# A change to a kernel

A Trainium2 kernel in raw Bass. Each change is traced through the code before it is run; then its result is given, and at the end why.

## The inputs

From the reference program:

~~~python
kernel_name = 'mk_adaln_d1_jaxref_r8_7e01bd'
~~~

The reference program's inputs, by name, type and shape:

~~~text
L0_attn_x: float32 [16, 256, 256]
L0_attn_w_qkv: float32 [768, 256]
L0_attn_b_qkv: float32 [768]
L0_attn_w_o: float32 [256, 256]
L0_attn_b_o: float32 [256]
L0_ffn_router_w: float32 [8, 256]
L0_ffn_gate_w: float32 [8, 512, 256]
L0_ffn_up_w: float32 [8, 512, 256]
L0_ffn_down_w: float32 [8, 256, 512]
L0_c: float32 [16, 256]
L0_wmod: float32 [256, 1536]
~~~

## The kernel

This version passes the check below. Parts that the changes do not touch are left out, as marked.

~~~python
from contextlib import ExitStack
import concourse.bass as bass
from concourse import mybir
F32 = mybir.dt.float32
F16 = mybir.dt.float16
ALU = mybir.AluOpType
ACT = mybir.ActivationFunctionType
AX = mybir.AxisListType
P = 128
B, S, D = 16, 256, 256
H, HD = 16, 16
E, I = 8, 512
KD = D // P
TT = S // P
NT = B * TT
# ... lines 16 to 20 left out
XS = 16.0
WS = 256.0
QS = XS / HD ** 0.5
SS = XS * XS
MAXK = 256.0
VW = 32
STACK = 3 * HD
# ... lines 28 to 30 left out
NB = B * S // TB
# ... lines 32 to 35 left out
GU_SCALE = XS * WS
WPIECE = 2 * KD * P
STAGED = 2 * KD * I + IJ * D
class Batch:
    def __init__(self, half, par):
        self.half, self.par = half, par
        self.n = 2 * half + par
    def at(self, d):
        p = self.par + d
        return Batch(self.half + p // 2, p % 2)
    @property
    def real(self):
        return not isinstance(self.n, int) or 0 <= self.n < B
def wait(engine, sem, value):
    if isinstance(value, int) and value <= 0:
        return
    engine.wait_ge(sem, value)
def adaln_block(nc, x, wqkv_t, bqkv_p, wo_t, b_o, router_t, gate_t, up_t, down_t, c_t, wmod, out):
    with ExitStack() as ctx:
        def sb(name, shape, dt=F32):
            return ctx.enter_context(nc.sbuf_tensor(name, shape, dt))
        def sem(name):
            return ctx.enter_context(nc.semaphore(name))
        bank = ctx.enter_context(nc.psum_tensor("bank", [P, 8, 512], F32))
        acc = sb("acc", [P, NT, D])
        h2h = sb("h2h", [P, KD, B * S], F16)
        h2l = sb("h2l", [P, KD, B * S], F16)
# ... lines 63 to 70 left out
        bias_p = sb("bias_p", [P, 6])
        bias_s = sb("bias_s", [P, 6])
        bo_bc = sb("bo_bc", [P, D])
        silu_c = sb("silu_c", [P, KD, B])
        tanh_c = sb("tanh_c", [P, KD, B])
        modv = sb("modv", [P, 4, KD, B])
        gate_r = sb("gate_r", [B, 2, D])
# ... lines 78 to 80 left out
        xa = sb("xa", [P, 2, TT, D])
# ... lines 82 to 124 left out
        before = sb("before", [P, TT, E, E])
        ties = sb("ties", [P, TT, E, E])
        cum = sb("cum", [P, TT, E])
        gate_s, gate_m = xn2[0:B, :, :], h2T[0:B, :, :]
# ... lines 129 to 154 left out
        wmod32 = accf[:, o_mod:o_qkv].rearrange("p (k n) -> p k n", k=KD)
        wq32 = accf[:, o_qkv:o_wo].rearrange("p (k n) -> p k n", k=KD)
        wo32 = accf[:, o_wo:o_r].rearrange("p (k n) -> p k n", k=KD)
        wr32 = accf[:, o_r:o_c].rearrange("p (k n) -> p k n", k=KD)
        c32 = accf[:, o_c:o_c + KD * B].rearrange("p (k n) -> p k n", k=KD)
        staged_gu = staged[:, 0:2 * KD * I].rearrange("p (g n) -> p g n", g=2 * KD)
        staged_dn = staged[:, 2 * KD * I:STAGED]
        q_d = nc.dram_tensor("q_scratch", [2, 2, D, S], F16, kind="Internal").ap()
        k_d = nc.dram_tensor("k_scratch", [2, 2, D, S], F16, kind="Internal").ap()
        x1_d = nc.dram_tensor("residual", [B, S, D], F32, kind="Internal").ap()
        gates_d = nc.dram_tensor("gates_scratch", [2, B, D], F32, kind="Internal").ap()
        names = """c_in wmod_in wqkv_in wo_in bias_in bo_in bias_s_ready ident_ready tanhc_ready siluc_ready mod_done
            modv_ready gr_ready gates_ready gates_out wsplit_h wsplit_l consts_ready pow_ready
            ga_in scr_written st1_ready halves1_ready parts1_ready mv1_ready ve1_ready rs1_ready xn1_ready t1_done hT_ready hh_ready hl_ready
            qp_done q32_ready qh_ready ql_ready kp_done k32_ready kh_ready kl_ready vp_done v_ready
            sc_done max_done nmt_done nm_ready scT_done exp_done pv_done au_ready tn_done rec_ready at_ready
            ta_done aT_ready ah_ready al_ready op_done proj_ready gated_ready x1_ready
            st2_ready halves2_ready parts2_ready mv2_ready ve2_ready rs2_ready xn2_ready t2_done h2T_ready h2h_ready h2l_ready
            rt_done lmax_ready lsh_ready pexp_ready rsum_ready prec_ready rp_ready before_ready ties_ready
            tied_ready joined_ready weighed_ready cum_ready w_ready
            gu_in dn_in wgu_h wgu_l wdn_h wdn_l gu_done th_ready sg_ready hf_ready hidh_ready hidl_ready
            y_done acc_ready gb_in fin_mul fin_add out_done
            gue_done the_ready sge_ready hfe_ready hideh_ready hidel_ready ye_done x1f_in last_in last_mul last_add""".split()
        s = {n: sem(n) for n in names}
        x_in = [sem(f"x_in{p}") for p in range(2)]
# ... lines 180 to 189 left out
        def run_stage_one(engine, iteration, between={}):
            for n in range(-3, 4):
                if n in between:
                    between[n]()
                iteration(Batch(n // 2, n % 2))
            with engine.Fori(2, (B - 2) // 2) as half:
                iteration(Batch(half, 0))
                iteration(Batch(half, 1))
            for n in range(B - 2, B + 2):
                if n in between:
                    between[n]()
                iteration(Batch(n // 2, n % 2))
# ... lines 202 to 207 left out
            with engine.Fori(0, LATE - 1) as e:
                middle(e)
                step(e, NB - 1, 1, before=(e, NB - 2), refill_gu=True)
                step(e + 1, 0, 0, before=(e, NB - 1), refill_dn=True)
            middle(LATE - 1)
            step(LATE - 1, NB - 1, 1, before=(LATE - 1, NB - 2))
            drain(LATE - 1, NB - 1, 1)
# ... lines 215 to 224 stand in the diff
            def load_expert(e):
                for g, w in enumerate((gate_t, up_t)):
                    sp.dma_start(staged_gu[:, g * KD:(g + 1) * KD, :],
                                 w[bass.ds(e, 1)].rearrange("a (k p) i -> p (a k) i", p=P)).then_inc(s["gu_in"], 16)
                sp.dma_start(staged_dn.rearrange("p (j d) -> p j d", j=IJ),
                             down_t[bass.ds(e, 1)].rearrange("a (j p) d -> p (a j) d", p=P)).then_inc(s["dn_in"], 16)
            def store_gates():
                wait(sp, s["gates_ready"], 2)
                sp.dma_start(gates_d.rearrange("g b d -> b g d"), gate_r[:, :, :]).then_inc(s["gates_out"], 16)
            def load_first():
                wait(sp, s["consts_ready"], 4)
# ... lines 236 to 245 stand in the diff
                    wait(sp, s["ql_ready"], n.n + 1)
                    for part, src in enumerate((qh, ql)):
                        sp.dma_start(q_d[n.par, part].rearrange("(k p) s -> p k s", p=P), src[:, :, :]).then_inc(s["scr_written"], 16)
                if c.real:
                    wait(sp, x1_out[c.par], 16 * c.half)
                    wait(sp, s["xn2_ready"], TT * c.n - TT)
                    sp.dma_start(xr[:, c.par, :, :],
                                 x[bass.ds(c.n, 1)].rearrange("a (t p) d -> p (a t) d", p=P)).then_inc(xr_in[c.par], 16)
# ... lines 254 to 257 left out
                if n.real:
                    wait(sp, s["kh_ready"], n.n + 1)
                    wait(sp, s["kl_ready"], n.n + 1)
                    for part, src in enumerate((kh, kl)):
# ... lines 262 to 264 left out
                    for odd in range(2):
                        for r, (qpart, kpart) in enumerate(((0, 0), (0, 1), (1, 0))):
# ... lines 267 to 270 left out
                if o.real:
                    wait(sp, s["x1_ready"], o.n + 1)
                    sp.dma_start(x1_d[bass.ds(o.n, 1)].rearrange("a (t p) d -> p (a t) d", p=P),
                                 xr[:, o.par, :, :]).then_inc(x1_out[o.par], 16)
                if c.real:
                    if isinstance(c.n, int) and c.n == 0:
                        wait(sp, s["gates_out"], 16)
                    wait(sp, s["gated_ready"], c.n)
                    sp.dma_start(ga_bc[:, :], gates_d[0, bass.ds(c.n, 1), :].rearrange("a d -> (a d)").partition_broadcast(P)).then_inc(s["ga_in"], 16)
# ... lines 280 to 285 left out
            run_stage_one(sp, iteration, {-1: load_first, 0: store_gates, 1: lambda: load_next(1), B - 2: lambda: load_next(2)})
            with sp.Fori(EARLY + 1, E) as e:
                load_next(e)
            for p in range(2):
                wait(sp, x1_out[p], 16 * B // 2)
            def finish(blk):
                sp.dma_start(gb_bc[:, :, :].rearrange("p b d -> p (b d)"),
                             gates_d[1, bass.ds(2 * blk, 2), :].rearrange("b d -> (b d)").partition_broadcast(P)).then_inc(s["gb_in"], 16)
                sp.dma_start(x1f, x1_d[bass.ds(2 * blk, 2)].rearrange("b (t p) d -> p (b t) d", p=P)).then_inc(s["x1f_in"], 16)
                wait(sp, s["fin_add"], blk + 1)
                sp.dma_start(out[bass.ds(2 * blk, 2)].rearrange("b (t p) d -> p (b t) d", p=P),
# ... lines 297 to 309 left out
        def _(pool):
            pool.memset(ident[:, :], 0.0).then_inc(s["ident_ready"], 1)
            pool.wait_ge(s["ident_ready"], 1)
            pool.affine_select(out=ident[:, :], in_=ident[:, :], compare_op=ALU.not_equal, fill=1.0, base=0,
                               pattern=[[-1, P]], channel_multiplier=1).then_inc(s["ident_ready"], 1)
            pool.memset(halfpow[:, :], -0.5).then_inc(s["pow_ready"], 1)
            pool.memset(eps[:, :], EPS).then_inc(s["pow_ready"], 1)
            pool.wait_ge(s["pow_ready"], 2)
            pool.memset(earlier[:, :, :], 1.0).then_inc(s["consts_ready"], 1)
            pool.wait_ge(s["consts_ready"], 1)
            pool.affine_select(out=earlier[:, :, :], in_=earlier[:, :, :], compare_op=ALU.is_gt, fill=0.0, base=0,
                               pattern=[[1, E], [-1, E]], channel_multiplier=0).then_inc(s["consts_ready"], 1)
# ... lines 322 to 328 stand in the diff
                for q in range(CLEARED):
                    pool.memset(acc[:, q * NT // CLEARED:(q + 1) * NT // CLEARED, :].rearrange("p t d -> p (t d)"), 0.0).then_inc(s["acc_ready"], 1)
            def inverse_deviation(mv, ve, rs, mv_sem, ve_sem, rs_sem, n):
                pool.wait_ge(s[mv_sem], TT * (n + 1))
                pool.tensor_tensor(ve[:, :], mv[:, :, 1], eps[:, :], ALU.add).then_inc(s[ve_sem], 1)
                pool.wait_ge(s[ve_sem], n + 1)
                pool.tensor_tensor(rs[:, :], ve[:, :], halfpow[:, :], ALU.pow).then_inc(s[rs_sem], 1)
            def hidden_low(a, i):
# ... lines 337 to 340 left out
            def iteration(c):
# ... lines 342 to 360 left out
                if o.real:
                    wait(pool, s["proj_ready"], o.n + 1)
                    wait(pool, s["ga_in"], 16 * (o.n + 1))
                    pool.tensor_tensor(proj[:, :, :], proj[:, :, :], ga_bc[:, :].unsqueeze(1).to_broadcast([P, TT, D]),
                                       ALU.mult).then_inc(s["gated_ready"], 1)
# ... lines 366 to 368 left out
                    pool.tensor_tensor(tile, tile, proj[:, :, :], ALU.add).then_inc(s["x1_ready"], 1)
# ... lines 370 to 377 left out
            def finish(blk):
# ... lines 379 to 381 left out
                for b in range(2):
                    pool.tensor_tensor(fin[:, TT * b:TT * (b + 1), :], acc[:, bass.ds(BT * blk + TT * b, TT), :],
                                       gb_bc[:, b, :].unsqueeze(1).to_broadcast([P, TT, D]), ALU.mult).then_inc(s["fin_mul"], 1)
                pool.wait_ge(s["x1f_in"], 16 * (blk + 1))
                pool.wait_ge(s["fin_mul"], 2 * (blk + 1))
                pool.tensor_tensor(fin, fin, x1f, ALU.add).then_inc(s["fin_add"], 1)
# ... lines 388 to 391 left out
        def _(act):
            act.wait_ge(s["c_in"], 16)
            act.activation(tanh_c[:, :, :], c32, ACT.Tanh, scale=0.5).then_inc(s["tanhc_ready"], 1)
            act.wait_ge(s["wqkv_in"], 16)
            act.activation(wq_h[:, :, :], wq32, ACT.Copy, scale=WS).then_inc(s["wsplit_h"], 1)
            act.wait_ge(s["wo_in"], 32)
            act.activation(wo_h[:, :, :], wo32, ACT.Copy, scale=WS).then_inc(s["wsplit_h"], 1)
            act.activation(wr_h[:, :, :], wr32, ACT.Copy, scale=WS).then_inc(s["wsplit_h"], 1)
            def modulated(dst, src, norm, n, done):
                for k in range(KD):
                    act.activation(dst[:, k, :], src[:, k, :], ACT.Identity, scale=modv[:, 2 * norm + 1, k, bass.ds(n, 1)],
                                   bias=modv[:, 2 * norm, k, bass.ds(n, 1)]).then_inc(s[done], 1)
            def split_gu(place, j):
                act.activation(gu_h[:, place, j, :].rearrange("p (g m) -> p g m", g=2 * KD), staged_gu[:, :, j * P:(j + 1) * P],
                               ACT.Copy, scale=WS).then_inc(s["wgu_h"], 1)
            def split_dn(place, e):
                act.wait_ge(s["dn_in"], 16 * (e + 1))
                act.activation(dn_h[:, place, :, :].rearrange("p j d -> p (j d)"), staged_dn, ACT.Copy, scale=WS).then_inc(s["wdn_h"], 1)
            def first_late(j):
                if j == 0:
                    act.wait_ge(s["gu_in"], 32 * (EARLY + 1))
                    act.wait_ge(s["gue_done"], CHUNKS * (B - 1) + IJ)
                split_gu(0, j)
            def tanh_piece(c, a, i):
                if a.real:
                    wait(act, s["gue_done"], CHUNKS * a.n + i + 1)
                    wait(act, s["sge_ready"], CHUNKS * a.n + i)
                    act.activation(th_e[:, :], bank[:, early_bank(c, i), 0:S], ACT.Tanh, scale=0.5 / GU_SCALE).then_inc(s["the_ready"], 1)
# ... lines 420 to 424 left out
            def iteration(c):
                n, o, a = c.at(1), c.at(-1), c.at(-2)
                misc = [bank[:, 6 + i, :].rearrange("p (k s) -> p k s", k=2) for i in range(2)]
                def exponentials(pair):
                    if c.real:
# ... lines 430 to 433 left out
                        act.activation(prob[:, pair // 2 % 2, r:r + 2, :, :].rearrange("p a b c -> p (a b c)"),
                                       bank[:, r:r + 2, :].rearrange("p a b -> p (a b)"),
                                       ACT.Exp, scale=1.0 / SS).then_inc(s["exp_done"], 1)
                def sums(half):
                    if c.real:
                        wait(act, s["pv_done"], GROUPS * c.n + 2 * (half + 1))
                        wait(act, s["tn_done"], TT * c.n)
                        act.activation(au[:, 2 * half:2 * half + 2, :].rearrange("p g s -> p (g s)"), bank[:, 4, :],
                                       ACT.Copy).then_inc(s["au_ready"], 1)
                if isinstance(c.n, int) and c.n == B + 1:
# ... lines 444 to 450 left out
                    act.wait_ge(s["ye_done"], TT * (EARLY * (B - 1) + 1))
# ... lines 452 to 454 left out
                if n.real:
                    if isinstance(n.n, int) and n.n == 0:
                        act.wait_ge(s["modv_ready"], 2)
                        act.wait_ge(s["bias_s_ready"], 3)
# ... lines 459 to 467 left out
                if n.real:
                    wait(act, s["qp_done"], n.n + 1)
                    wait(act, s["ql_ready"], n.n)
                    for m in range(2):
                        act.activation(q32[:, m, :], misc[1][:, m, :], ACT.Identity, scale=QS / GU_SCALE,
                                       bias=bias_s[:, m:m + 1]).then_inc(s["q32_ready"], 1)
# ... lines 474 to 477 left out
                if n.real:
                    wait(act, s["kp_done"], n.n + 1)
                    wait(act, s["kl_ready"], n.n)
                    for m in range(2):
                        act.activation(k32[:, m, :], misc[0][:, m, :], ACT.Identity, scale=XS / GU_SCALE,
                                       bias=bias_s[:, 2 + m:3 + m]).then_inc(s["k32_ready"], 1)
# ... lines 484 to 487 left out
                if o.real:
                    wait(act, s["ta_done"], o.n + 1)
                    wait(act, s["al_ready"], o.n)
                    for k in range(KD):
                        act.activation(aT[:, k, :], misc[1][:, k, :], ACT.Identity, scale=XS,
                                       bias=bias_s[:, 4 + k:5 + k]).then_inc(s["aT_ready"], 1)
# ... lines 494 to 496 left out
                if n.real:
                    wait(act, s["vp_done"], n.n + 1)
                    wait(act, s["pv_done"], GROUPS * (n.n - 1))
                    if isinstance(n.n, int) and n.n < 2:
                        act.wait_ge(s["consts_ready"], 4)
                    for t in range(TT):
                        act.activation(vx[:, n.par, t, :, 0:HD], misc[0][:, t, :].rearrange("p (h d) -> p h d", h=H),
                                       ACT.Copy, scale=1.0 / GU_SCALE).then_inc(s["v_ready"], 1)
# ... lines 505 to 509 left out
                if isinstance(c.n, int) and c.n == 1:
                    split_early(1)
                exponentials(0)
                exponentials(1)
                tanh_piece(c, a, 6)
                exponentials(2)
                hidden_high(a, 6)
                exponentials(3)
                exponentials(4)
                tanh_piece(c, a, 7)
                exponentials(5)
# ... lines 521 to 526 stand in the diff
                exponentials(6)
                if o.real:
                    wait(act, s["h2T_ready"], 2 * (o.n + 1))
                    act.activation(h2h[:, :, bass.ds(S * o.n, S)], h2T[:, :, :], ACT.Copy).then_inc(s["h2h_ready"], 1)
                exponentials(7)
                sums(1)
                if o.real:
                    wait(act, s["lsh_ready"], o.n + 1)
                    wait(act, s["rp_ready"], o.n)
                    act.activation(pexp[:, :, :], lsh[:, :, :], ACT.Exp, scale=1.0 / GU_SCALE).then_inc(s["pexp_ready"], 1)
# ... lines 537 to 542 left out
            def step(e, blk, par, before, refill_gu=False, refill_dn=False):
                done = IJ * (NB * e + blk)
                for j in range(IJ):
                    wait(act, s["gu_done"], done + j + 1)
                    wait(act, s["sg_ready"], done + j - 1)
                    act.activation(th[j % 2], bank[:, 2 * (j % 2), :], ACT.Tanh, scale=0.5 / GU_SCALE).then_inc(s["th_ready"], 1)
# ... lines 549 to 552 left out
                            act.wait_ge(s["gu_in"], 32 * (EARLY + e + 2))
                        split_gu(0, j)
                if refill_dn:
                    wait(act, s["y_done"], BT * NB * e)
                    split_dn(0, EARLY + e)
            run_stage_two(act, step, lambda e, blk, par: None)
        @block.vector
        def _(dve):
# ... lines 561 to 570 stand in the diff
                                         in0=staged_gu[:, :, j * P:(j + 1) * P], scalar=WS,
                                         in1=gu_h[:, place, j, :].rearrange("p (g m) -> p g m", g=2 * KD),
                                         op0=ALU.mult, op1=ALU.subtract).then_inc(s["wgu_l"], 1)
            def split_dn(place, e):
                dve.wait_ge(s["wdn_h"], e + 1)
                dve.scalar_tensor_tensor(out=dn_l[:, place, :, :].rearrange("p j d -> p (j d)"), in0=staged_dn, scalar=WS,
                                         in1=dn_h[:, place, :, :].rearrange("p j d -> p (j d)"),
                                         op0=ALU.mult, op1=ALU.subtract).then_inc(s["wdn_l"], 1)
            def split_expert(place, e):
# ... lines 580 to 599 stand in the diff
                dve.scalar_tensor_tensor(out=gate_m[:, :, :], in0=gate_s[:, :, :], scalar=-1.0, in1=gate_r[:, :, :],
                                         op0=ALU.add, op1=ALU.mult).then_inc(s["gr_ready"], 1)
                dve.wait_ge(s["gr_ready"], 3)
                for g, scale in enumerate((1.0, 1.0 / WS)):
                    dve.tensor_scalar(gate_m[:, g, :], gate_m[:, g, :], GATE_MIN, scale, ALU.max, ALU.mult).then_inc(s["gr_ready"], 1)
                dve.wait_ge(s["gr_ready"], 5)
                for g in range(2):
                    dve.scalar_tensor_tensor(out=gate_r[:, g, :], in0=gate_s[:, g, :], scalar=-1.0, in1=gate_m[:, g, :],
                                             op0=ALU.add, op1=ALU.mult).then_inc(s["gates_ready"], 1)
                dve.wait_ge(s["consts_ready"], 2)
                dve.wait_ge(s["bo_in"], 16)
            def statistics(stats, parts, mv, of, src, n):
# ... lines 612 to 617 left out
                dve.tensor_tensor(total, even, odd, ALU.add).then_inc(halves_sem, 1)
                dve.tensor_tensor(apart, even[:, :, 0], odd[:, :, 0], ALU.subtract).then_inc(halves_sem, 1)
                wait(dve, halves_sem, 2 * (n + 1))
                dve.scalar_tensor_tensor(out=apart2, in0=apart, scalar=0.25, in1=apart, op0=ALU.mult, op1=ALU.mult).then_inc(parts_sem, 1)
                dve.tensor_scalar(mv[:, :, 0], total[:, :, 0], 0.5, None, ALU.mult).then_inc(mv_sem, 1)
                wait(dve, parts_sem, n + 1)
                dve.scalar_tensor_tensor(out=mv[:, :, 1], in0=total[:, :, 1], scalar=1.0 / D, in1=apart2,
                                         op0=ALU.mult, op1=ALU.add).then_inc(mv_sem, 1)
            def normalise(xn, mv, rs, done, src):
                for t in range(TT):
                    dve.tensor_scalar(xn[:, t, :], src[:, t, :], mv[:, t, 0:1], rs[:, t:t + 1], ALU.subtract, ALU.mult).then_inc(s[done], 1)
            def route_logits(o):
                wait(dve, s["rt_done"], o.n + 1)
                logits = bank[:, 6, 0:TT * E].rearrange("p (t e) -> p t e", t=TT)
# ... lines 632 to 637 left out
            def route_sum(a):
                wait(dve, s["pexp_ready"], a.n + 1)
                dve.tensor_reduce(psum_r[:, :], pexp[:, :, :], AX.X, ALU.add).then_inc(s["rsum_ready"], 1)
                wait(dve, s["rsum_ready"], a.n + 1)
                dve.reciprocal(prec[:, :], psum_r[:, :]).then_inc(s["prec_ready"], 1)
            def route_probabilities(a):
                wait(dve, s["prec_ready"], a.n + 1)
                dve.tensor_tensor(rp[:, :, :], pexp[:, :, :], prec[:, :].unsqueeze(2).to_broadcast([P, TT, E]),
                                  ALU.mult).then_inc(s["rp_ready"], 1)
            def route_order(a):
# ... lines 648 to 651 left out
                dve.tensor_tensor(ties[:, :, :, :], ties[:, :, :, :], earlier[:, :, :].unsqueeze(1).to_broadcast([P, TT, E, E]),
                                  ALU.mult).then_inc(s["tied_ready"], 1)
            def route_join(a):
                wait(dve, s["before_ready"], a.n + 1)
                wait(dve, s["tied_ready"], a.n + 1)
                dve.tensor_tensor(before[:, :, :, :], before[:, :, :, :], ties[:, :, :, :], ALU.add).then_inc(s["joined_ready"], 1)
            def route_weigh(a):
                wait(dve, s["joined_ready"], a.n + 1)
                dve.tensor_tensor(ties[:, :, :, :], before[:, :, :, :], other, ALU.mult).then_inc(s["weighed_ready"], 1)
            def route_cumulate(a):
                wait(dve, s["weighed_ready"], a.n + 1)
                dve.tensor_reduce(cum[:, :, :], ties[:, :, :, :], AX.X, ALU.add).then_inc(s["cum_ready"], 1)
            def route_weights(a):
                wait(dve, s["cum_ready"], a.n + 1)
                dve.scalar_tensor_tensor(out=wts[:, bass.ds(TT * a.n, TT), :], in0=cum[:, :, :], scalar=TOP_P, in1=rp[:, :, :],
                                         op0=ALU.is_le, op1=ALU.mult).then_inc(s["w_ready"], 1)
            def gated_piece(c, a, i):
                if a.real:
                    wait(dve, s["the_ready"], CHUNKS * a.n + i + 1)
                    wait(dve, s["hfe_ready"], CHUNKS * a.n + i)
                    dve.scalar_tensor_tensor(out=sg_e[:, :], in0=th_e[:, :], scalar=1.0, in1=bank[:, early_bank(c, i), 0:S],
                                             op0=ALU.add, op1=ALU.mult).then_inc(s["sge_ready"], 1)
                    wait(dve, s["sge_ready"], CHUNKS * a.n + i + 1)
                    wait(dve, s["hidel_ready"], CHUNKS * a.n + i - 1)
                    dve.scalar_tensor_tensor(out=hf_e[:, i % 2, :], in0=sg_e[:, :], scalar=0.5 / GU_SCALE ** 2,
                                             in1=bank[:, early_bank(c, i), S:2 * S], op0=ALU.mult, op1=ALU.mult).then_inc(s["hfe_ready"], 1)
            def early_share(c, a, e):
                if a.real:
# ... lines 680 to 682 left out
                    for t in range(TT):
                        tile = acc[:, bass.ds(TT * a.n + t, 1), :].rearrange("p a d -> p (a d)")
                        dve.scalar_tensor_tensor(out=tile, in0=bank[:, down_bank(c, e), t * D:(t + 1) * D],
                                                 scalar=wts[:, bass.ds(TT * a.n + t, 1), e:e + 1].rearrange("p a b -> p (a b)"),
                                                 in1=tile, op0=ALU.mult, op1=ALU.add).then_inc(s["acc_ready"], 1)
            def iteration(c):
                n, o, a, m = c.at(1), c.at(-1), c.at(-2), c.at(2)
                def maxima(c, pair):
# ... lines 691 to 696 left out
                    dve.tensor_reduce(mx[:, :, :, pair].rearrange("p t o -> p o t"),
                                      bank[:, r:r + 2, :].rearrange("p o (t s) -> p o t s", t=TT),
                                      AX.X, ALU.max).then_inc(s["max_done"], 1)
                def first_late(j):
                    if isinstance(c.n, int) and c.n == B + 1:
# ... lines 702 to 710 left out
                if o.real:
                    wait(dve, s["ta_done"], o.n)
                    for t in range(TT):
                        heads = bank[:, 7 - t, :].rearrange("p (h w) -> p h w", h=H)
                        wait(dve, s["tn_done"], TT * o.n + t + 1)
                        dve.reciprocal(rec[:, t, :], heads[:, :, HD]).then_inc(s["rec_ready"], 1)
                    for t in range(TT):
                        heads = bank[:, 7 - t, :].rearrange("p (h w) -> p h w", h=H)
                        wait(dve, s["rec_ready"], TT * o.n + t + 1)
                        dve.tensor_tensor(at[:, t, :].rearrange("p (h d) -> p h d", h=H), heads[:, :, 0:HD],
                                          rec[:, t, :].unsqueeze(2).to_broadcast([P, H, HD]), ALU.mult).then_inc(s["at_ready"], 1)
# ... lines 722 to 733 left out
                if c.real:
                    wait(dve, s["nmt_done"], c.n + 1)
                    wait(dve, nm_in[1 - c.par], 32 * (c.at(-1).half + 1))
                    dve.tensor_scalar(nm[:, :], bank[0:H, 7, 0:S], -1.0 / MAXK, None, ALU.mult).then_inc(s["nm_ready"], 1)
                if o.real:
                    wait(dve, s["op_done"], o.n + 1)
                    wait(dve, s["x1_ready"], o.n)
                    dve.scalar_tensor_tensor(out=proj[:, :, :], in0=bank[:, 6, :].rearrange("p (t d) -> p t d", t=TT),
                                             scalar=1.0 / GU_SCALE, in1=bo_bc[:, :].unsqueeze(1).to_broadcast([P, TT, D]),
                                             op0=ALU.mult, op1=ALU.add).then_inc(s["proj_ready"], 1)
# ... lines 744 to 747 left out
                if m.real:
                    wait(dve, x_in[m.par], 16 * (m.half + 1))
                    statistics(bn1, parts1, mv1, 1, xa[:, m.par, :, :], m.n)
# ... lines 751 to 753 left out
                if isinstance(c.n, int) and c.n == 1:
# ... lines 755 to 768 left out
                else:
                    early_share(c, a, 0)
                if m.real:
                    wait(dve, s["rs1_ready"], m.n + 1)
                    wait(dve, s["t1_done"], m.n)
                    normalise(xn1, mv1, rs1, "xn1_ready", xa[:, m.par, :, :])
                if o.real:
                    wait(dve, s["h2h_ready"], o.n + 1)
# ... lines 777 to 782 stand in the diff
                if isinstance(c.n, int) and c.n == B + 1:
                    split_dn(0, EARLY)
                early_share(c, a, 1)
                if o.real:
                    route_logits(o)
                maxima(n, 1)
            run_stage_one(dve, iteration, {-1: modulation_and_weights})
            def add_share(e, blk, t):
                done = BT * (NB * e + blk) + t
                wait(dve, s["y_done"], done + 1)
                tile = acc[:, bass.ds(BT * blk + t, 1), :].rearrange("p a d -> p (a d)")
                dve.scalar_tensor_tensor(out=tile, in0=bank[:, 4 + t, 0:D],
                                         scalar=wts[:, bass.ds(BT * blk + t, 1), bass.ds(EARLY + e, 1)].rearrange("p a b -> p (a b)"),
                                         in1=tile, op0=ALU.mult, op1=ALU.add).then_inc(s["acc_ready"], 1)
            def step(e, blk, par, before, refill_gu=False, refill_dn=False):
                done = IJ * (NB * e + blk)
                for j in range(IJ):
                    wait(dve, s["th_ready"], done + j + 1)
                    dve.scalar_tensor_tensor(out=sg[j % 2], in0=th[j % 2], scalar=1.0, in1=bank[:, 2 * (j % 2), :],
                                             op0=ALU.add, op1=ALU.mult).then_inc(s["sg_ready"], 1)
                    wait(dve, s["sg_ready"], done + j + 1)
                    dve.scalar_tensor_tensor(out=hf[j % 2], in0=sg[j % 2], scalar=0.5 / GU_SCALE ** 2,
                                             in1=bank[:, 2 * (j % 2) + 1, :], op0=ALU.mult, op1=ALU.mult).then_inc(s["hf_ready"], 1)
# ... lines 806 to 815 left out
            def drain(e, blk, par):
                dve.wait_ge(s["last_in"], 32)
                for t in range(BT):
                    add_share(e, blk, t)
                    tile = acc[:, BT * blk + t, :]
                    wait(dve, s["acc_ready"], CLEARED + NT * (E - 1) + BT * blk + t + 1)
                    dve.tensor_tensor(tile, tile, gbl[:, t // TT, :], ALU.mult).then_inc(s["last_mul"], 1)
                    wait(dve, s["last_mul"], t + 1)
                    dve.tensor_tensor(tile, tile, x1l[:, t, :], ALU.add).then_inc(s["last_add"], 1)
# ... lines 825 to 847 stand in the diff
                return mm
            def iteration(c):
                n, o, a = c.at(1), c.at(-1), c.at(-2)
                def gate_up_piece(i):
                    if a.real:
                        e, j = i // IJ, i % IJ
                        wait(pe, s["wgu_l"], i + 1)
                        if i == 0:
# ... lines 856 to 859 left out
                        if spare:
                            wait(pe, s["exp_done"], PAIRS * B)
                        elif i == 0 and not o.real:
                            wait(pe, s["acc_ready"], CLEARED + TT * EARLY * a.n)
                        tokens = bass.ds(S * a.n, S)
                        for g in range(2):
                            mm = product(bank[:, early_bank(c, i), g * S:(g + 1) * S],
# ... lines 867 to 869 left out
                        mm.then_inc(s["gue_done"], 1)
                def early_down(e, t):
                    if a.real:
                        if t == 0:
                            wait(pe, s["wdn_l"], e + 1)
                            wait(pe, s["hidel_ready"], CHUNKS * a.n + IJ * (e + 1))
                            if not c.real:
                                wait(pe, s["au_ready"], 2 * B)
# ... lines 878 to 882 left out
                        mm = product(bank[:, down_bank(c, e), t * D:(t + 1) * D],
                                     lambda j: (hid_eh[:, e, j, t * P:(t + 1) * P], hid_el[:, e, j, t * P:(t + 1) * P]),
                                     lambda j: (dn_h[:, e, j, :], dn_l[:, e, j, :]), IJ)
                        mm.then_inc(s["ye_done"], 1)
                def scores(c, pair):
# ... lines 888 to 895 left out
                    for t in range(TT):
                        for odd in range(2):
                            rows = slice(64 * odd, 64 * odd + STACK)
                            mm = pe.matmul(bank[:, 2 * (pair % 2) + odd, t * S:(t + 1) * S],
                                           qst[rows, c.par, pair, t * P:(t + 1) * P], kst[rows, c.par, pair, :],
                                           start=True, stop=True)
                    mm.then_inc(s["sc_done"], 1)
                def scores_transposed(pair):
# ... lines 904 to 911 left out
                    for t in range(TT):
                        for odd in range(2):
                            rows = slice(64 * odd, 64 * odd + STACK + 1)
                            mm = pe.matmul(bank[:, 2 * (pair % 2) + odd, t * S:(t + 1) * S],
                                           kst[rows, c.par, pair, t * P:(t + 1) * P], qst[rows, c.par, pair, :],
                                           start=True, stop=True)
                    mm.then_inc(s["scT_done"], 1)
                def weighted_values(group):
# ... lines 920 to 926 left out
                    for t in range(TT):
                        for i in range(4):
                            mm = pe.matmul(bank[VW * i:VW * (i + 1), 4, (group % 2) * S:(group % 2 + 1) * S],
# ... lines 930 to 932 left out
                    mm.then_inc(s["pv_done"], 1)
                def transpose_tiles(which, src, done):
                    for k in range(KD):
                        for t in range(TT):
                            mm = pe.transpose(bank[:, which, k * S + t * P:k * S + (t + 1) * P], src[:, t, k * P:(k + 1) * P], ident[:, :])
                    mm.then_inc(s[done], 1)
                def ln1_transposed():
                    if n.real:
                        if isinstance(c.n, int) and c.n < 2:
                            wait(pe, s["v_ready"], TT * n.n)
                        wait(pe, s["lsh_ready"], c.n - 1)
                        wait(pe, s["xn1_ready"], TT * (n.n + 1))
                        transpose_tiles(6, xn1, "t1_done")
                def attention_by_token(t):
                    if o.real:
# ... lines 948 to 955 left out
                            wait(pe, s["lsh_ready"], o.n)
                        for g in range(4):
                            mm = pe.transpose(bank[:, 7 - t, g * P:(g + 1) * P], au[:, g, t * P:(t + 1) * P], ident[:, :])
                        mm.then_inc(s["tn_done"], 1)
                def q_or_k(which):
                    if n.real:
                        done, piece = (("qp_done", 0), ("kp_done", 2))[which]
# ... lines 963 to 970 stand in the diff
                            wait(pe, s["q32_ready"], 2 * n.n)
                        else:
                            wait(pe, s["hT_ready"], 2 * (n.n + 1))
                        for m in range(2):
                            cols = slice((piece + m) * P, (piece + m + 1) * P)
                            mm = product(bank[:, 7 - which, m * S:(m + 1) * S],
                                         lambda k: (wq_h[:, k, cols], wq_l[:, k, cols]),
                                         lambda k: (hh[:, k, :], hl[:, k, :]), KD)
                        mm.then_inc(s[done], 1)
# ... lines 980 to 985 left out
                def v():
                    if n.real:
                        wait(pe, s["k32_ready"], 2 * (n.n + 1))
                        for t in range(TT):
                            mm = product(bank[:, 6, t * D:(t + 1) * D],
                                         lambda k: (hh[:, k, t * P:(t + 1) * P], hl[:, k, t * P:(t + 1) * P]),
                                         lambda k: (wq_h[:, k, 2 * D:3 * D], wq_l[:, k, 2 * D:3 * D]), KD)
                        mm.then_inc(s["vp_done"], 1)
                def maxima_transposed():
                    if c.real:
                        wait(pe, s["max_done"], PAIRS * (c.n + 1))
                        if o.real:
                            wait(pe, s["aT_ready"], 2 * (o.n + 1))
                        elif n.real:
                            wait(pe, s["q32_ready"], 2 * (n.n + 1))
                        for t in range(TT):
                            mm = pe.transpose(bank[0:H, 7, t * P:(t + 1) * P],
                                              mx[:, t, :, :].rearrange("p o s -> p (o s)"), ident[:, :])
                        mm.then_inc(s["nmt_done"], 1)
                def output_projection():
                    if o.real:
                        wait(pe, s["ah_ready"], o.n + 1)
                        wait(pe, s["al_ready"], o.n + 1)
                        if n.real:
                            wait(pe, s["v_ready"], TT * (n.n + 1))
                        for t in range(TT):
                            mm = product(bank[:, 6, t * D:(t + 1) * D],
                                         lambda k: (ah[:, k, t * P:(t + 1) * P], al[:, k, t * P:(t + 1) * P]),
                                         lambda k: (wo_h[:, k, :], wo_l[:, k, :]), KD)
                        mm.then_inc(s["op_done"], 1)
                def ln2_transposed():
# ... lines 1017 to 1023 left out
                def router():
                    if o.real:
                        wait(pe, s["h2h_ready"], o.n + 1)
                        wait(pe, s["h2l_ready"], o.n + 1)
                        for t in range(TT):
                            tokens = bass.ds(S * o.n + t * P, P)
                            mm = product(bank[:, 6, t * E:(t + 1) * E],
                                         lambda k: (h2h[:, k, tokens], h2l[:, k, tokens]),
                                         lambda k: (wr_h[:, k, :], wr_l[:, k, :]), KD)
                        mm.then_inc(s["rt_done"], 1)
# ... lines 1034 to 1069 left out
                scores_transposed(2)
                weighted_values(0)
                scores_transposed(3)
                scores_transposed(4)
                gate_up_piece(7)
                scores_transposed(5)
                weighted_values(1)
                ln2_transposed()
# ... lines 1078 to 1083 stand in the diff
                router()
                weighted_values(3)
                scores(n, 1)
            run_stage_one(pe, iteration)
            def gate_up(e, blk, j, first):
                done = IJ * (NB * e + blk)
                if first:
                    wait(pe, s["wgu_l"], IJ * (EARLY + e) + j + 1)
                wait(pe, s["hf_ready"], done + j - 1)
                tokens = bass.ds(TB * blk, TB)
                for g in range(2):
                    mm = product(bank[:, 2 * (j % 2) + g, :],
# ... lines 1096 to 1098 left out
                mm.then_inc(s["gu_done"], 1)
            def down(e, blk, par, t):
# ... lines 1101 to 1105 left out
                mm = product(bank[:, 4 + t, 0:D],
                             lambda j: (hid_h[:, par, j, t * P:(t + 1) * P], hid_l[:, par, j, t * P:(t + 1) * P]),
                             lambda j: (dn_h[:, 0, j, :], dn_l[:, 0, j, :]), IJ)
                mm.then_inc(s["y_done"], 1)
            def step(e, blk, par, before, refill_gu=False, refill_dn=False):
                for j in range(IJ):
                    gate_up(e, blk, j, first=(before is None or refill_dn))
# ... lines 1113 to 1116 left out
                if before is None:
                    pe.wait_ge(s["lsh_ready"], B)
# ... lines 1119 to 1122 left out
            pe.wait_ge(s["hfe_ready"], CHUNKS * B)
            run_stage_two(pe, step, drain)
def kernel(**inputs):
# ... lines 1126 to 1129 left out
    arrays = {
# ... lines 1131 to 1140 left out
        "wmod": t("L0_wmod"),
# ... lines 1142 to 1145 left out
    out = nc.dram_tensor("out", (B, S, D), F32, kind="ExternalOutput").ap()
# ... lines 1147 to 1149 left out
~~~

## The check

Each version is built for the chip and then run in the instruction-level simulator with its race detector on. The run must end, and the outputs must be finite and agree with the reference within bounds. A version can fail by a data race, a semaphore race, a deadlock, NaN or inf, wrong values, a read of memory that it has not written, or a refusal by the build. The simulator fills memory that was never written with NaN and refuses most reads of bytes that still belong to an earlier tile.

## Change 1, to the kernel above

~~~diff
--- before.py
+++ after.py
@@ -215,10 +215,17 @@
         block = ctx.enter_context(nc.Block())
         @block.sync
         def _(sp):
+            def load_x(m):
+                wait(sp, s["xn1_ready"], TT * (m.n - 1))
+                sp.dma_start(xa[:, m.par, :, :],
+                             x[bass.ds(m.n, 1)].rearrange("a (t p) d -> p (a t) d", p=P)).then_inc(x_in[m.par], 16)
             sp.dma_start(c32, c_t.rearrange("(k p) b -> p k b", p=P)).then_inc(s["c_in"], 16)
-            sp.dma_start(wmod32, wmod.rearrange("(k p) n -> p k n", p=P)).then_inc(s["wmod_in"], 16)
+            wmod_rows = wmod.rearrange("(k p) n -> p k n", p=P)
+            sp.dma_start(wmod32[:, :, 0:2 * D], wmod_rows[:, :, 0:2 * D]).then_inc(s["wmod_in"], 16)
+            load_x(Batch(0, 0))
             sp.dma_start(bias_p[:, :], bqkv_p).then_inc(s["bias_in"], 16)
             sp.dma_start(wq32, wqkv_t.rearrange("(k p) n -> p k n", p=P)).then_inc(s["wqkv_in"], 16)
+            sp.dma_start(wmod32[:, :, 2 * D:6 * D], wmod_rows[:, :, 2 * D:6 * D]).then_inc(s["wmod_in"], 16)
             sp.dma_start(wo32, wo_t.rearrange("(k p) n -> p k n", p=P)).then_inc(s["wo_in"], 16)
             sp.dma_start(wr32, router_t.rearrange("(k p) n -> p k n", p=P)).then_inc(s["wo_in"], 16)
             sp.dma_start(bo_bc[:, :], b_o.partition_broadcast(P)).then_inc(s["bo_in"], 16)
@@ -236,10 +243,8 @@
                 load_expert(0)
             def iteration(c):
                 n, o, ahead = c.at(1), c.at(-1), c.at(2)
-                if ahead.real:
-                    wait(sp, s["xn1_ready"], TT * (ahead.n - 1))
-                    sp.dma_start(xa[:, ahead.par, :, :],
-                                 x[bass.ds(ahead.n, 1)].rearrange("a (t p) d -> p (a t) d", p=P)).then_inc(x_in[ahead.par], 16)
+                if ahead.real and not (isinstance(ahead.n, int) and ahead.n == 0):
+                    load_x(ahead)
                 if n.real:
                     wait(sp, stack_in[n.par], 12 * 16 * n.half)
                     wait(sp, s["qh_ready"], n.n + 1)
@@ -322,7 +327,7 @@
             pool.memset(kst[:, :, :, :].rearrange("p a b c -> p (a b c)"), MAXK).then_inc(s["consts_ready"], 1)
             pool.memset(vx[:, :, :, :, :].rearrange("p a b c d -> p (a b c d)"), 1.0).then_inc(s["consts_ready"], 1)
             def clear_acc():
-                pool.wait_ge(s["mod_done"], 2)
+                pool.wait_ge(s["mod_done"], 3)
                 pool.wait_ge(s["siluc_ready"], 1)
                 pool.wait_ge(s["wsplit_h"], 3)
                 pool.wait_ge(s["wsplit_l"], 3)
@@ -521,6 +526,8 @@
                 sums(0)
                 hidden_high(a, 7)
                 if o.real:
+                    if isinstance(o.n, int) and o.n == 0:
+                        act.wait_ge(s["modv_ready"], 4)
                     wait(act, s["t2_done"], o.n + 1)
                     wait(act, s["h2l_ready"], o.n)
                     modulated(h2T, misc[1], 1, o.n, "h2T_ready")
@@ -561,10 +568,6 @@
             dve.wait_ge(s["tanhc_ready"], 1)
             dve.scalar_tensor_tensor(out=silu_c[:, :, :], in0=tanh_c[:, :, :], scalar=1.0, in1=c32,
                                      op0=ALU.add, op1=ALU.mult).then_inc(s["siluc_ready"], 1)
-            dve.wait_ge(s["bias_in"], 16)
-            for first, scale in ((0, QS), (2, XS), (4, XS)):
-                dve.tensor_scalar(bias_s[:, first:first + 2], bias_p[:, first:first + 2], scale, None,
-                                  ALU.mult).then_inc(s["bias_s_ready"], 1)
             def split_gu(place, count, j):
                 dve.wait_ge(s["wgu_h"], count)
                 dve.scalar_tensor_tensor(out=gu_l[:, place, j, :].rearrange("p (g m) -> p g m", g=2 * KD),
@@ -580,20 +583,26 @@
                 for j in range(IJ):
                     split_gu(place, IJ * e + j + 1, j)
                 split_dn(place, e)
+            def modulation(norm):
+                dve.wait_ge(s["mod_done"], norm + 1)
+                made = bank[:, 6 - 2 * norm, 0:2 * KD * B].rearrange("p (w n) -> p w n", w=2)
+                kept = modv[:, 2 * norm:2 * norm + 2, :, :].rearrange("p w k b -> p w (k b)")
+                dve.tensor_scalar(kept[:, 0, :], made[:, 0, :], XS / 2, None, ALU.mult).then_inc(s["modv_ready"], 1)
+                dve.tensor_scalar(kept[:, 1, :], made[:, 1, :], XS / 2, XS, ALU.mult, ALU.add).then_inc(s["modv_ready"], 1)
             def modulation_and_weights():
-                dve.wait_ge(s["mod_done"], 1)
-                made = bank[:, 6, 0:4 * KD * B].rearrange("p (l w n) -> p l w n", l=2, w=2)
-                kept = modv[:, :, :, :].rearrange("p (l w) k b -> p l w (k b)", w=2)
-                dve.tensor_scalar(kept[:, :, 0, :], made[:, :, 0, :], XS / 2, None, ALU.mult).then_inc(s["modv_ready"], 1)
-                dve.tensor_scalar(kept[:, :, 1, :], made[:, :, 1, :], XS / 2, XS, ALU.mult, ALU.add).then_inc(s["modv_ready"], 1)
-                dve.wait_ge(s["mod_done"], 2)
-                rows = bank[0:B, 7, :].rearrange("b (g d) -> b g d", g=2)
-                dve.tensor_scalar(gate_r[:, :, :], rows, 0.5, None, ALU.mult).then_inc(s["gr_ready"], 1)
+                modulation(0)
+                dve.wait_ge(s["bias_in"], 16)
+                for first, scale in ((0, QS), (2, XS), (4, XS)):
+                    dve.tensor_scalar(bias_s[:, first:first + 2], bias_p[:, first:first + 2], scale, None,
+                                      ALU.mult).then_inc(s["bias_s_ready"], 1)
                 for count, (lo, full, hi) in enumerate(((wq_l, wq32, wq_h), (wo_l, wo32, wo_h), (wr_l, wr32, wr_h))):
                     dve.wait_ge(s["wsplit_h"], count + 1)
                     dve.scalar_tensor_tensor(out=lo[:, :, :], in0=full, scalar=WS, in1=hi[:, :, :],
                                              op0=ALU.mult, op1=ALU.subtract).then_inc(s["wsplit_l"], 1)
             def gates():
+                dve.wait_ge(s["mod_done"], 3)
+                rows = bank[0:B, 5, :].rearrange("b (g d) -> b g d", g=2)
+                dve.tensor_scalar(gate_r[:, :, :], rows, 0.5, None, ALU.mult).then_inc(s["gr_ready"], 1)
                 dve.wait_ge(s["gr_ready"], 1)
                 dve.tensor_scalar(gate_s[:, :, :], gate_r[:, :, :], 0.0, 2.0, ALU.is_ge, ALU.mult).then_inc(s["gr_ready"], 1)
                 dve.wait_ge(s["gr_ready"], 2)
@@ -777,6 +786,7 @@
                     dve.tensor_tensor(h2l[:, :, bass.ds(S * o.n, S)], h2T[:, :, :], h2h[:, :, bass.ds(S * o.n, S)],
                                       ALU.subtract).then_inc(s["h2l_ready"], 1)
                 if isinstance(c.n, int) and c.n == -1:
+                    modulation(1)
                     gates()
                     split_expert(0, 0)
                 maxima(n, 0)
@@ -825,23 +835,27 @@
             run_stage_two(dve, step, drain)
         @block.tensor
         def _(pe):
+            def modulation(norm):
+                for q in range(2):
+                    for m in range(KD):
+                        at_col = (q * KD + m) * B
+                        col = (3 * norm + q) * D + m * P
+                        for k in range(KD):
+                            mm = pe.matmul(bank[:, 6 - 2 * norm, at_col:at_col + B], wmod32[:, k, col:col + P],
+                                           silu_c[:, k, :], start=(k == 0), stop=(k == KD - 1))
+                mm.then_inc(s["mod_done"], 1)
+            def gates():
+                for g, col in enumerate((2, 5)):
+                    for k in range(KD):
+                        mm = pe.matmul(bank[0:B, 5, g * D:(g + 1) * D], silu_c[:, k, :], wmod32[:, k, col * D:(col + 1) * D],
+                                       start=(k == 0), stop=(k == KD - 1))
+                mm.then_inc(s["mod_done"], 1)
             pe.wait_ge(s["siluc_ready"], 1)
             pe.wait_ge(s["wmod_in"], 16)
-            for q, col in enumerate((0, 1, 3, 4)):
-                for m in range(KD):
-                    at_col = (q * KD + m) * B
-                    for k in range(KD):
-                        mm = pe.matmul(bank[:, 6, at_col:at_col + B], wmod32[:, k, col * D + m * P:col * D + (m + 1) * P],
-                                       silu_c[:, k, :], start=(k == 0), stop=(k == KD - 1))
-            mm.then_inc(s["mod_done"], 1)
-            for g, col in enumerate((2, 5)):
-                for k in range(KD):
-                    mm = pe.matmul(bank[0:B, 7, g * D:(g + 1) * D], silu_c[:, k, :], wmod32[:, k, col * D:(col + 1) * D],
-                                   start=(k == 0), stop=(k == KD - 1))
-            mm.then_inc(s["mod_done"], 1)
+            modulation(0)
             pe.wait_ge(s["ident_ready"], 2)
             pe.wait_ge(s["modv_ready"], 2)
-            def product(dst, weights, moving, pieces, count=None):
+            def product(dst, weights, moving, pieces):
                 terms = [pair for k in range(pieces) for pair in passes(*weights(k), *moving(k))]
                 for i, (w, a) in enumerate(terms):
                     mm = pe.matmul(dst, w, a, start=(i == 0), stop=(i == len(terms) - 1))
@@ -963,8 +977,7 @@
                         wait(pe, s["hh_ready"], n.n + 1)
                         wait(pe, s["hl_ready"], n.n + 1)
                         if isinstance(n.n, int) and n.n == 0:
-                            wait(pe, s["wsplit_l"], 3)
-                            wait(pe, s["gr_ready"], 1)
+                            wait(pe, s["wsplit_l"], 1)
                         if o.real:
                             wait(pe, s["at_ready"], TT * o.n + which + 1)
                         elif which == 0:
@@ -1078,6 +1091,10 @@
                 scores_transposed(6)
                 weighted_values(2)
                 scores_transposed(7)
+                if isinstance(c.n, int) and c.n == -1:
+                    wait(pe, s["wmod_in"], 32)
+                    modulation(1)
+                    gates()
                 early_down(1, 0)
                 scores(n, 0)
                 early_down(1, 1)
~~~

### Trace

1. The diff, hunk by hunk.
 - Sync: new `load_x`; the `wmod32` load is split into columns 0:512 and 512:1536, each adding 16 to `wmod_in`. `load_x(Batch(0, 0))` is hoisted between them, and `bias_p` and `wq32` loads also lie between.
 - Sync iteration: the x load is skipped for `ahead.n == 0`.
 - Pool `clear_acc`: `mod_done` 2 becomes 3.
 - Scalar: a new wait `modv_ready` 4 at `o.n == 0`.
 - Vector: the `bias_s` scaling moves later; new `modulation(norm)` reads bank 6 or 4 and writes a half of `modv`; `gates` reads bank 5 instead of 7 and waits `mod_done` 3; `modulation(1)` goes into iteration -1.
 - Tensor: `modulation` and `gates` become functions; only `modulation(0)` runs at the start, and the rest runs at the end of iteration -1 behind `wmod_in` 32. In `q_or_k`, `wsplit_l` 3 becomes 1 and the `gr_ready` wait goes. An unused argument of `product` goes.

2. `load_x` for tile 0. The wait is `TT * (0 - 1)` = -2, and `wait` returns for a value at or below 0. The DMA writes `xa[:, 0]` and raises `x_in[0]` to 16. At c = -2 the sync iteration has ahead.n = 0 and skips, so tile 0 loads once; c = -1 loads tile 1, c = 0 loads tile 2 behind `xn1_ready` 2. The vector side waits `16 * (m.half + 1)` = 16 for m = 0. In the hardware loop `c.n` is not an int, so the load runs. Counts hold.

3. Columns. `modulation(0)` reads `col = (0 + q) * 256 + m * 128`, at most 384 to 512, all in the first piece. `modulation(1)` reads 768 to 1280 and `gates` reads 512:768 and 1280:1536, all in the second piece. `at_col` ends at (1*2+1)*16+16 = 64, which equals `2 * KD * B` read by the vector side. `modv` rows 0,1 and 2,3 match `modulated`, which uses `2 * norm` for bias and `2 * norm + 1` for scale. Values and shapes are right.

4. `wmod_in`. Question: does `pe.wait_ge(s["wmod_in"], 16)` still mean that the first piece has landed?
 - The incrementers are now two DMAs: `wmod32[:, :, 0:2 * D]` with `then_inc(s["wmod_in"], 16)` and `wmod32[:, :, 2 * D:6 * D]` with `then_inc(s["wmod_in"], 16)`.
 - Between them on the sync queue stand `load_x(Batch(0, 0))`, whose wait is skipped, and the `bias_p` and `wq32` loads. None of these waits for the first piece. Both wmod DMAs can therefore be in flight together.
 - The Trainium skill's DMA page says a DMA's 16 is a sum of +1 writes by engines that finish independently, that completion is not FIFO per issuing engine, and that two in-flight DMAs sharing a semaphore can let a wait for the first pass on the second's early increments. For example, 15 from the first piece and 1 from the second make 16 while one engine's share of columns 0:512 is missing.
 - The other wait, 32, needs both in full and is sound. The wait at 16 is the first partial one on this semaphore; before the change there was one DMA and 16 was the full total.

5. Is there some other ordering that covers the wait at 16? The tensor queue waits first on `siluc_ready` 1, which comes from `tanhc_ready`, which comes from `c_in` 16. That is the DMA of `c32`, a different transfer. It says nothing about `wmod32`. The sync queue's next visible wait is on `consts_ready` 4 in `load_first`, after the start-up loads. So nothing orders the second piece's increments after the tensor engine's wait at 16, nor after the first piece's completion. The suspicion does not close.

6. Comparison with other multi-DMA semaphores. `wo_in` has two DMAs and its wait is 32, the total. `gu_in` gets 32 per expert and is waited at multiples of 32. `ga_in` is waited at `16 * (o.n + 1)`, but its DMA waits `gated_ready` c.n, which follows the pool's wait on the previous one. `x_in` and `xr_in` have one semaphore per parity. None of these excuses the new 16 out of 32.

7. Banks. Bank 6 is written by `modulation(0)`, and the tensor engine then waits `modv_ready` 2, so the vector reads end before bank 6 is reused by `transpose_tiles(6, ...)`. At c = -1 bank 4 receives `modulation(1)` and bank 5 `gates`. `weighted_values` at c = 0 rewrites bank 4. Before it comes `maxima_transposed`, which waits `max_done` `PAIRS * 1`; those maxima for tile 0 begin with `maxima(n, 0)`, placed after `modulation(1)` and `gates()` in the vector queue. If `maxima_transposed` is placed before the weighted values, the reads are covered; that call sits in omitted lines. Bank 5's next user goes through `down_bank` or `early_bank`, also omitted, and they act only for a.real, c at least 2.
 The dropped `gr_ready` 1 protected bank 7, which the gates no longer use.

8. `wsplit_l` 1. `q_or_k` and `v` read `wq_h` and `wq_l` only; the vector wrote `wq_l` first, after `wsplit_h` 1. `wo_l` is read in `output_projection` at c = 1 behind `al_ready`, and `wr_l` behind `h2l_ready`; the vector produced `h2l` at c = 1, after `modulation_and_weights` in its queue. The weights are written well earlier and are chained through those increments.

9. Waits for ever. The vector at c = -1 waits `mod_done` 2 and 3, which the tensor engine gives before `scores(n, 0)`; the vector takes `maxima(n, 0)` only afterwards. The tensor side needs `wmod_in` 32, and both DMAs are issued at start. The scalar's `modv_ready` 4 at c = 1 follows `modulation(1)` at c = -1. `clear_acc` waits `mod_done` 3; where it is called is left out, so a stall there cannot be excluded, yet nothing printed shows one. It does hold the clear back until both late tensor readers of `wmod32` are done.

10. `bias_s` now follows `modulation(0)`, and `act.wait_ge(s["bias_s_ready"], 3)` still covers its readers at `n.n == 0`. `silu_c` is a separate buffer, so the late tensor reads of it are safe. `modulation` has at most one PSUM input per vector instruction and writes fp32 SBUF, which is legal.

11. Weighing. The data flow, columns, banks and later counts are coherent in the printed lines. The fault met first is the start-up `pe.wait_ge(s["wmod_in"], 16)`: two unordered DMAs feed the semaphore, so different increments can meet the wait. This holds on every schedule as a missing order, at the first tensor instructions. The consequent read of `wmod32` against the DMA write would be a data race, but the wait itself is the cause and a detector of semaphore order meets it there. The forecast is a semaphore race, with a remaining possibility that the checker orders increments of one queue.

Verdict before the run: it fails with a semaphore race (chance of passing: 14 in 100).

### Result

The version failed with a semaphore race.

~~~text
SemaphoreRace: PE (I-4647) waits for semaphore $101 wmod_in >= 16, which can be met by SP (I-53) (incremented it to 16) and also by SP (I-57) (incremented it to 32): on hardware the wait may pass after either.
~~~

## Trying a fix

Step 4 already found this: I-53 is the load of `wmod32[:, :, 0:2 * D]`, I-57 that of columns `2 * D:6 * D`, and both raise $101 `wmod_in`, on which PE's I-4647 waits for 16. A separate semaphore for the second piece makes each wait a full total without holding back the sync queue.

~~~diff
--- before.py
+++ after.py
@@ -164,5 +164,5 @@
         x1_d = nc.dram_tensor("residual", [B, S, D], F32, kind="Internal").ap()
         gates_d = nc.dram_tensor("gates_scratch", [2, B, D], F32, kind="Internal").ap()
-        names = """c_in wmod_in wqkv_in wo_in bias_in bo_in bias_s_ready ident_ready tanhc_ready siluc_ready mod_done
+        names = """c_in wmod_in wmod_late_in wqkv_in wo_in bias_in bo_in bias_s_ready ident_ready tanhc_ready siluc_ready mod_done
             modv_ready gr_ready gates_ready gates_out wsplit_h wsplit_l consts_ready pow_ready
             ga_in scr_written st1_ready halves1_ready parts1_ready mv1_ready ve1_ready rs1_ready xn1_ready t1_done hT_ready hh_ready hl_ready
@@ -226,5 +226,5 @@
             sp.dma_start(bias_p[:, :], bqkv_p).then_inc(s["bias_in"], 16)
             sp.dma_start(wq32, wqkv_t.rearrange("(k p) n -> p k n", p=P)).then_inc(s["wqkv_in"], 16)
-            sp.dma_start(wmod32[:, :, 2 * D:6 * D], wmod_rows[:, :, 2 * D:6 * D]).then_inc(s["wmod_in"], 16)
+            sp.dma_start(wmod32[:, :, 2 * D:6 * D], wmod_rows[:, :, 2 * D:6 * D]).then_inc(s["wmod_late_in"], 16)
             sp.dma_start(wo32, wo_t.rearrange("(k p) n -> p k n", p=P)).then_inc(s["wo_in"], 16)
             sp.dma_start(wr32, router_t.rearrange("(k p) n -> p k n", p=P)).then_inc(s["wo_in"], 16)
@@ -1093,5 +1093,5 @@
                 scores_transposed(7)
                 if isinstance(c.n, int) and c.n == -1:
-                    wait(pe, s["wmod_in"], 32)
+                    wait(pe, s["wmod_late_in"], 16)
                     modulation(1)
                     gates()
~~~

Each of the two semaphores now has one DMA and one wait for its whole 16, so no other increment can meet either wait. The patch needs one more semaphore; the printed names number 115 before it. What remains is a fault that the first one hid: bank 4 or 5 reuse, the shortened `wsplit_l` wait, or the place of `clear_acc`, all resting partly on left-out lines. Their printed order looks sound, so passing is likelier than not. Chance of passing: 82 in 100.

The patched version passed the check.

The pass confirms that the shared count was the fault; the patched version was not run on a chip. The patch cures it and gives up one more semaphore, but no overlap and no part of the change. A wait for `wmod_in` 16 on the sync queue before the second load would also order the increments, but would hold back that queue. The forecast's doubts about banks 4 and 5, `wsplit_l` and `clear_acc` brought no failure, though none was tested alone.

## Why change 1 failed

The rule that decides the case is in the Trainium skill's DMA page: each engine of a DMA adds its own +1, and DMAs in flight on one semaphore can fill each other's count. Before the change one DMA loaded all of `wmod32`, so 16 was the whole total and no other increment could meet the wait. A run on a chip may go wrong too: `modulation(0)` could read stale weights (not run). The skill page reports such stale reads on trn2.

The trace in hindsight. The forecast was right, by the right cause. Step 4 decided it, and step 5 closed the escape by showing that `siluc_ready` traces back only to `c_in`; both hold.

Step 8 rested partly on a left-out line: the writer of `al_ready` is not printed, so its chain for `wo_l` was not shown. Steps 7 and 9 leaned on the unprinted places of `maxima_transposed` and `clear_acc`. The patched version keeps the shortened `wsplit_l` wait, those banks and those counts, and it passed, which settles them for the simulator only.

To carry over. When one DMA is split into two that keep its semaphore, check each wait for less than the new total: unless something orders the second DMA after that wait, or after the first DMA's completion, give each piece its own semaphore.
